# A change to a kernel

A Trainium2 kernel in Tile for eight cores. Each change is traced through the code before it is run; then its result is given, and at the end why.

## The inputs

From the reference program:

~~~python
kernel_name = 'mk_adaln_d1_jaxref_r8_79fd5a'
_drawn_inputs = setup_float32
def setup_float32(seed: int=0):
    np.random.seed(seed)
    _w = jnp.asarray
    def _L0_attn_setup():
        import jax, jax.numpy as jnp
        import numpy as np
        B, S, E = (2, 256, 128)
        H, W_SIZE = (16, 128)
        D = E // H
        key = jax.random.key(0)
        ks = jax.random.split(key, 7)
        std = 1.0 / np.sqrt(E)
        return {'x': jax.random.normal(ks[0], (B, S, E), dtype=jnp.float32), 'Wq': jax.random.normal(ks[1], (E, E), dtype=jnp.float32) * std, 'bq': jax.random.normal(ks[2], (E,), dtype=jnp.float32) * std, 'Wk': jax.random.normal(ks[3], (E, E), dtype=jnp.float32) * std, 'bk': jax.random.normal(ks[4], (E,), dtype=jnp.float32) * std, 'Wv': jax.random.normal(ks[5], (E, E), dtype=jnp.float32) * std, 'bv': jax.random.normal(ks[6], (E,), dtype=jnp.float32) * std}
    _L0_attn_in = _L0_attn_setup()
    def _L0_ffn_setup():
        import jax, jax.numpy as jnp
        import numpy as np
        D_MODEL = 128
        N_EXPERTS = 8
        TOP_K = 2
        FFN_HIDDEN = 4 * D_MODEL
        key = jax.random.key(0)
        ks = jax.random.split(key, 6)
        def xavier(k, shape):
            fan_in, fan_out = (shape[-2], shape[-1])
            lim = jnp.sqrt(6.0 / (fan_in + fan_out))
            return jax.random.uniform(k, shape, jnp.float32, -lim, lim)
        x = jax.random.normal(ks[0], (4, 256, D_MODEL), jnp.float32)
        w_gate = xavier(ks[1], (N_EXPERTS, D_MODEL))
        W1 = xavier(ks[2], (N_EXPERTS, D_MODEL, FFN_HIDDEN))
        b1 = jnp.zeros((N_EXPERTS, FFN_HIDDEN), jnp.float32)
        W2 = xavier(ks[3], (N_EXPERTS, FFN_HIDDEN, D_MODEL))
        b2 = jnp.zeros((N_EXPERTS, D_MODEL), jnp.float32)
        return {'x': x, 'w_gate': w_gate, 'W1': W1, 'b1': b1, 'W2': W2, 'b2': b2}
    _L0_ffn_in = _L0_ffn_setup()
    _L0_c = _w((lambda *s: np.random.randn(*s).astype(np.float32) * 0.05)(32, 128))
    _L0_wmod = _w((lambda *s: np.random.randn(*s).astype(np.float32) * 0.05)(128, 6 * 128) * 128 ** (-0.5))
    _d = {'L0_attn_x': _L0_attn_in['x'], 'L0_attn_Wq': _L0_attn_in['Wq'], 'L0_attn_bq': _L0_attn_in['bq'], 'L0_attn_Wk': _L0_attn_in['Wk'], 'L0_attn_bk': _L0_attn_in['bk'], 'L0_attn_Wv': _L0_attn_in['Wv'], 'L0_attn_bv': _L0_attn_in['bv'], 'L0_ffn_w_gate': _L0_ffn_in['w_gate'], 'L0_ffn_W1': _L0_ffn_in['W1'], 'L0_ffn_b1': _L0_ffn_in['b1'], 'L0_ffn_W2': _L0_ffn_in['W2'], 'L0_ffn_b2': _L0_ffn_in['b2'], 'L0_c': _L0_c, 'L0_wmod': _L0_wmod}
    _x0 = _d['L0_attn_x']
    _d['L0_attn_x'] = jax.random.normal(jax.random.fold_in(jax.random.key(0), 1), (32, 256, 128), dtype=_x0.dtype)
    del _x0
    return _d
def setup_float32(seed=0):
    import zlib
    import numpy as np
    out = dict(_drawn_inputs(seed))
    spreads = {'L0_ffn_b1': (0.0, 0.764), 'L0_ffn_b2': (0.0, 0.611)}
    factors = {'L0_attn_bq': 8.0, 'L0_attn_bk': 8.0, 'L0_attn_bv': 8.0}
    for name, (base, spread) in spreads.items():
        noise = np.random.default_rng([zlib.crc32(name.encode()), seed]).standard_normal(out[name].shape)
        drawn = base * np.exp(spread * noise) if base else spread * noise
        out[name] = jnp.asarray(drawn.astype(out[name].dtype))
    for name, factor in factors.items():
        out[name] = (out[name] * factor).astype(out[name].dtype)
    return out
def setup_inputs():
    return {k: jnp.asarray(v).astype(jnp.bfloat16) for k, v in setup_float32(0).items()}
~~~

## The kernel

This version passes the check below. Parts that the changes do not touch are left out, as marked.

~~~python
import concourse.bass as bass
from concourse import mybir
from concourse.bass import MemoryType
F32 = mybir.dt.float32
BF16 = mybir.dt.bfloat16
I32 = mybir.dt.int32
ALU = mybir.AluOpType
ACTF = mybir.ActivationFunctionType
ENG = mybir.EngineType
AXX = mybir.AxisListType.X
NB = 4
S = 256
E = 128
H = 16
D = 8
NX = 8
HC = 4
SCALE = float(D) ** -0.5
LIMIT = 128
def input_shard_spec():
    shard = ("core_a", "core_b", "hbm")
    return {"L0_attn_x": (shard, None, None), "L0_c": (shard, None)}
def kernel(tc, ins, outs):
    nc = tc.nc
    x, out = ins["L0_attn_x"], outs[0]
# ... lines 26 to 33 stand in the diff
    ):
        xn = cp.tile([128, 2, NB, E], BF16, name="xn")
        xr = cp.tile([128, NB, 2, E], BF16, name="xr")
        c_sb = cp.tile([NB, E], BF16, name="c_sb")
        wq_sb = cp.tile([128, 3, E], BF16, name="wq_sb")
        wmod_sb = cp.tile([128, 6, E], BF16, name="wmod_sb")
        w1_sb = cp.tile([128, NX, 512], BF16, name="w1_sb")
        w2_sb = cp.tile([128, NX * HC, E], BF16, name="w2_sb")
# ... lines 42 to 62 stand in the diff
        warm = cp.tile([128, 512], BF16, name="warm")
# ... lines 64 to 73 stand in the diff
        half8 = cp.tile([128, 8], F32, name="half8")
# ... lines 75 to 84 stand in the diff
        in_s = [True]
        def tps(dtype=F32, shape=(128, 512), name="t"):
            if in_s[0]:
                return ps_s.tile(list(shape), dtype, name=name, tag="s")
            return ps_t.tile(list(shape), dtype, name=name, tag="t")
        def dummy(n, ap):
            for _ in range(n):
                nc.tensor.matmul(ap, warm[:, 0:128], warm[:], start=True, stop=True)
        warm_ps = ps_o.tile([128, 512], F32, name="warm_ps", tag="o")
        dummy(5, warm_ps[:])
        pc = tps(BF16, (128, 8), name="p_c")
        nc.tensor.transpose(pc[:, 0:NB], c_sb[:], ident[0:NB, 0:NB])
        th_ = cp.tile([128, NB], F32, name="th_")
        nc.scalar.activation(th_[:], pc[:, 0:NB], ACTF.Tanh, scale=0.5)
        silu2 = cp.tile([128, NB], BF16, name="silu2")
        def stats2(srcs, tag):
            n = len(srcs)
            st = wp.tile([128, n, 6], F32, name="st", tag="st" + tag)
            mv = wp.tile([128, n, 2], F32, name="mv", tag="mv" + tag)
            rs = wp.tile([128, n], F32, name="rs", tag="rs" + tag)
            for i, s in enumerate(srcs):
                nc.vector.bn_stats(st[:, i, :], s)
            for i in range(n):
                nc.vector.bn_aggr(mv[:, i, :], st[:, i, :])
            nc.vector.tensor_scalar(rs[:], mv[:, :, 1], 1e-5, None, ALU.add)
            return mv, rs
        def rsqrt(rs):
            n = rs.shape[1]
            nc.gpsimd.tensor_tensor(rs[:], rs[:], half8[:, 0:n], ALU.pow)
        def weight_T(i):
            p = tps(BF16, (128, 128), name="p_w")
            nc.tensor.transpose(p[:], wq_sb[:, i, :], ident[:])
# ... lines 117 to 125 stand in the diff
            rsqrt(ln0[k][1])
            if k == 0:
                nc.vector.scalar_tensor_tensor(silu2[:], th_[:], 1.0, pc[:, 0:NB], ALU.add, ALU.mult)
        pm = tps(F32, (128, 6, NB), name="pm")
        for n in range(6):
# ... lines 131 to 146 stand in the diff
        hT = cp.tile([128, NB, S], BF16, name="hT")
        def ln1_z(th, k, mv, rs):
            z = wp.tile([128, 2, E], BF16, name="z1", tag="z1%d" % k)
            for i in range(2):
                nc.vector.tensor_scalar(z[:, i, :], xn[:, th, 2 * k + i, :], mv[:, i, 0:1], rs[:, i : i + 1], ALU.subtract, ALU.mult)
            return z
        def ln1_T(z):
            p = tps(BF16, (128, 2, 128), name="p_z")
            for i in range(2):
                nc.tensor.transpose(p[:, i, :], z[:, i, :], ident[:])
            return p
        def ln1_evac(th, k, p, act):
            for i in range(2):
                b = 2 * k + i
                dst = hT[:, b, th * 128 : th * 128 + 128]
                if act:
                    nc.scalar.activation(dst, p[:, i, :], ACTF.Identity, scale=mod[:, 1, b : b + 1], bias=mod[:, 0, b : b + 1])
                else:
                    nc.vector.tensor_scalar(dst, p[:, i, :], mod[:, 1, b : b + 1], mod[:, 0, b : b + 1], ALU.mult, ALU.add)
# ... lines 166 to 215 stand in the diff
        gates = cp.tile([128, 2, NB, E], F32, name="gates")
# ... lines 217 to 274 stand in the diff
            nc.vector.tensor_tensor(x1[:, bs, :, cols], x1[:, bs, :, cols], xr[:, bs, :, cols], ALU.add)
        def guard(dst):
            rv = recs[:].rearrange("p g x -> p (g x)")
            g1 = wp.tile([128, 128], F32, name="g1_")
            nc.vector.tensor_scalar(g1[:], rv, 1e-30, None, ALU.is_ge)
            g2 = wp.tile([128, 128], F32, name="g2_")
# ... lines 281 to 318 stand in the diff
            mv, rs = stats2([x1[:, c, r, :] for c, r in tiles], "b")
            yield
            rsqrt(rs)
            yield
            z = wp.tile([128, 4, E], BF16, name="z2", tag="z2")
            for i, (c, r) in enumerate(tiles):
                nc.vector.tensor_scalar(z[:, i, :], x1[:, c, r, :], mv[:, i, 0:1], rs[:, i : i + 1], ALU.subtract, ALU.mult)
            yield
            p = tps(BF16, (128, 4, 128), name="p_z2")
            for i in range(4):
                nc.tensor.transpose(p[:, i, :], z[:, i, :], ident[:])
            for i, c in enumerate(cs):
                nc.vector.tensor_scalar(h2T[:, c, :], p[:, 2 * i : 2 * i + 2].rearrange("p a b -> p (a b)"), mod[:, 4, c : c + 1], mod[:, 3, c : c + 1], ALU.mult, ALU.add)
            yield
            pl = tps(F32, (128, 4, NX), name="p_l")
            for i, (c, r) in enumerate(tiles):
                nc.tensor.matmul(pl[:, i, :], h2T[:, c, r * 128 : (r + 1) * 128], wgT[:], start=True, stop=True)
            lg = wp.tile([128, 4, NX], F32, name="lg")
            nc.vector.tensor_copy(lg[:], pl[:])
            m8 = wp.tile([128, 4, 8], F32, name="m8")
# ... lines 339 to 341 left out
            df = wp.tile(sh4, F32, name="df")
            nc.vector.tensor_tensor(df[:], lg[:], m8[:, :, 0:1].to_broadcast(sh4), ALU.subtract)
            sel = wp.tile(sh4, F32, name="sel")
            nc.vector.tensor_tensor(sel[:], lg[:], m8[:, :, 1:2].to_broadcast(sh4), ALU.is_ge)
            yield
            tt = wp.tile(sh4, F32, name="tt")
            nc.scalar.activation(tt[:], df[:], ACTF.Tanh, scale=0.5)
            yield
            den = wp.tile(sh4, F32, name="den")
            nc.vector.tensor_scalar(den[:], tt[:], -1.0, 1.0, ALU.mult, ALU.add)
            nc.vector.reciprocal(den[:], den[:])
            ex = wp.tile(sh4, F32, name="ex")
            nc.vector.scalar_tensor_tensor(ex[:], tt[:], 1.0, den[:], ALU.add, ALU.mult)
            sm = wp.tile([128, 4, 1], F32, name="sm")
            nc.vector.reduce_sum(sm[:], ex[:], axis=AXX)
            nc.vector.reciprocal(sm[:], sm[:])
            nc.vector.tensor_tensor(ex[:], ex[:], sel[:], ALU.mult)
            nc.vector.tensor_tensor(cw[:, cs[0] : cs[1] + 1].rearrange("p a r e -> p (a r) e"), ex[:], sm[:].to_broadcast(sh4), ALU.mult)
            yield
# ... lines 361 to 363 left out
        def small_T():
            p = tps(BF16, (128, 64), name="p_sm")
            nc.tensor.transpose(p[:, 0:32], b1_sb[:], ident[0:32, 0:32])
            nc.tensor.transpose(p[:, 32:40], wg_sb[:], ident[0:NX, 0:NX])
            nc.vector.tensor_copy(smal[:, 0:40], p[:, 0:40])
            nc.vector.tensor_copy(wgT[:], smal[:, 32:40])
        def gate_rows():
            g2 = mod[:, 2::3, :]
            sg = cp.tile([128, 2, NB], F32, name="g_sg")
            nc.vector.tensor_scalar(sg[:], g2, 0.0, 0.5, ALU.is_ge, ALU.subtract)
            ab = cp.tile([128, 2, NB], F32, name="g_ab")
            nc.vector.tensor_tensor(ab[:], g2, sg[:], ALU.mult)
            gc = cp.tile([128, 2, NB], F32, name="g_c")
            nc.vector.tensor_scalar(ab[:], ab[:], 4.0, 0.5, ALU.mult, ALU.max)
            nc.vector.tensor_tensor(gc[:], ab[:], sg[:], ALU.mult)
            hi = cp.tile([128, 2, NB], BF16, name="g_hi")
            nc.vector.tensor_copy(hi[:], gc[:])
            lo = cp.tile([128, 2, NB], BF16, name="g_lo")
            nc.vector.tensor_tensor(lo[:], gc[:], hi[:], ALU.subtract)
            yield
            for i in range(2):
                for hb in range(2):
                    p = tps(F32, (128, 2, 128), name="p_gt")
                    for b in range(2):
                        for k, part in enumerate((hi, lo)):
# ... lines 389 to 398 stand in the diff
            for _, rs in stats:
                rsqrt(rs)
# ... lines 401 to 442 stand in the diff
        nc.gpsimd.memset(obs[0][:, 4 * E : NC0], 1.0)
        accs, pys, gs_of, phs = {}, {}, {}, {}
        def ffn_bias(half):
            cwb = wp.tile([128, 4, NX], BF16, name="cwb")
            nc.vector.tensor_copy(cwb[:], cw[:, 2 * half : 2 * half + 2].rearrange("p a r e -> p (a r) e"))
            pcw = tps(BF16, (128, 512), name="p_cw")
            for t in range(4):
                nc.tensor.transpose(pcw[0:NX, t * 128 : (t + 1) * 128], cwb[:, t, :], ident[:])
            cwT = wp.tile([NX, 512], BF16, name="cwT")
            nc.vector.tensor_copy(cwT[:], pcw[0:NX, :])
            yield
            pb = tps(F32, (128, 4, E), name="p_b")
            for t in range(4):
                nc.tensor.matmul(pb[:, t, :], cwT[:, t * 128 : (t + 1) * 128], b2_sb[:], start=True, stop=True)
            nc.vector.tensor_tensor(accs[half][:], accs[half][:], pb[:], ALU.add)
            yield
        def g1(half, e, hp):
            rhs = h2T[:, 2 * half : 2 * half + 2, :].rearrange("p a b -> p (a b)")
            ph = ps_s.tile([128, 2, 512], F32, name="p_h", tag="s")
            phs[(half, e, hp)] = ph
            for k in range(2):
                hc = hp * 2 + k
                nc.tensor.matmul(ph[:, k, :], w1_sb[:, e, hc * 128 : (hc + 1) * 128], rhs, start=True, stop=True)
        def gelu(half, e, hp):
            ph = phs.pop((half, e, hp))
            for k in range(2):
                hc = hp * 2 + k
                g = gp.tile([128, 512], BF16, name="g")
                nc.scalar.activation(g[:], ph[:, k, :], ACTF.Gelu, bias=b1T[:, e * HC + hc : e * HC + hc + 1])
                gs_of.setdefault((half, e), []).append(g)
        def g2(half, e, part):
            pool, tag = ((ps_o, "o"), (ps_t, "t"))[part]
            py, gs = pool.tile([128, 2, E], F32, name="p_y", tag=tag), gs_of[(half, e)]
            if e == 0 and part == 0:
                accs[half] = wp.tile([128, 4, E], F32, name="acc")
            acc = accs[half]
            for t in (2 * part, 2 * part + 1):
                for hc in range(HC):
                    nc.tensor.matmul(py[:, t % 2, :], gs[hc][:, t * 128 : (t + 1) * 128], w2_sb[:, e * HC + hc, :], start=(hc == 0), stop=(hc == HC - 1))
            for t in (2 * part, 2 * part + 1):
                wcol = cw[:, 2 * half + t // 2, t % 2, e : e + 1]
                if e == 0:
                    nc.vector.tensor_scalar(acc[:, t, :], py[:, t % 2, :], wcol, None, ALU.mult)
                else:
                    nc.vector.scalar_tensor_tensor(acc[:, t, :], py[:, t % 2, :], wcol, acc[:, t, :], ALU.mult, ALU.add)
        def finish_half(half):
            acc = accs[half]
            for bi in range(2):
                av = acc[:, 2 * bi : 2 * bi + 2, :]
                nc.vector.tensor_tensor(av, av, gates[:, 1, half * 2 + bi, :][:, None, :].to_broadcast([128, 2, E]), ALU.mult)
                nc.vector.tensor_tensor(obs[half][:, bi * 256 : bi * 256 + 256].rearrange("p (r e) -> p r e", r=2), av, x1[:, half * 2 + bi], ALU.add)
        ov = out.rearrange("(k h b) (p r) e -> h p k b r e", k=8, h=2, r=2)
        def gather(half):
            ev, iv = everys[half][:], obs[half][:]
            with tc.collective(replica_groups=[list(range(8))], shared_outs=[ev], sems=1) as cc:
                (recv,) = cc.sems
                cc.remote_dma_broadcast_einops(ev, iv, remote_sem=recv, repeat="R p f -> S p R f")
                cc.wait_inc(recv, 16, acquire=[ev])
# ... lines 501 to 507 stand in the diff
        pz = ln1_T(z1)
        dummy(2, warm_alt[:])
# ... lines 510 to 562 stand in the diff
        halfsteps = [(half, e, hp) for half in range(2) for e in range(NX) for hp in range(2)]
        g1(*halfsteps[0])
        pend = []
        for k, (half, e, hp) in enumerate(halfsteps):
            gelu(half, e, hp)
            if k + 1 < len(halfsteps):
                g1(*halfsteps[k + 1])
            if k < 3:
                next(st_post[0], None)
            if k >= 2:
                ph, pe, _ = halfsteps[k - 2]
                g2(ph, pe, hp)
                if pe == NX - 1 and hp == 1:
                    finish_half(ph)
                    gather(ph)
            if 3 <= k:
                next(b0, None)
            if 3 <= k:
                next(post1, None)
            if 20 <= k:
                next(b1, None)
            if k == 30:
                ok8 = wp.tile([128, 1], BF16, name="ok8")
                nc.vector.tensor_reduce(ok8[:], everys[0][:, :, 4 * E], AXX, ALU.min)
                pg = tps(F32, (128, 8), name="p_g")
                nc.tensor.matmul(pg[0:1, 0:1], ok8[:], ones1[:], start=True, stop=True)
                fl = wp.tile([1, 1], I32, name="fl")
# ... lines 590 to 596 left out
        with tc.If(good < LIMIT):
            safe_attention()
            for pr in range(2):
                residual(slice(2 * pr, 2 * pr + 2), slice(0, E))
                for _ in post(pr):
                    pass
            for half in range(2):
                for e in range(NX):
                    gs_of.pop((half, e), None)
# ... lines 606 to 610 left out
                for _ in ffn_bias(half):
# ... lines 612 to 614 left out
~~~

## The check

Each version is built for the chip and then run in the instruction-level simulator with its race detector on. The run must end, and the outputs must be finite and agree with the reference within bounds. A version can fail by a data race, a semaphore race, a deadlock, NaN or inf, wrong values, a read of memory that it has not written, or a refusal by the build. The simulator fills memory that was never written with NaN and refuses most reads of bytes that still belong to an earlier tile. Tile gives a tile its slot at its first write; tiles of one tag take their slots in the order in which the code first writes them, while other ready work may be reordered; a deadlock over slots is found when the kernel is built. The race detector takes semaphore waits and drains, with what follows from them, as order. Queue order serves between TensorE's matmuls and transposes, except in the row-tile case below; on another engine it does not order a compute instruction's write after an earlier compute instruction's read, whatever the distance. It also counts as data races, when nothing orders them, two engines on one PSUM bank and 32-partition quadrant, reads included; two matmuls from different row tiles of one tiling mode into one bank and quadrant; and two Pool instructions in which different Q7 cores both read or both write the same 16 partitions, the cores being counted from each operand's start partition. A wait on an engine's compute instruction covers its earlier compute instructions. Most reads of SBUF or PSUM bytes last written under another tensor's name are refused, padding included.

## Change 1, to the kernel above

~~~diff
--- before.py
+++ after.py
@@ -26,8 +26,9 @@
     with (
         tc.sbuf_pool(name="const", bufs=1) as cp,
         tc.sbuf_pool(name="work", bufs=2) as wp,
-        tc.sbuf_pool(name="probs", bufs=7) as pp,
+        tc.sbuf_pool(name="probs", bufs=12) as pp,
         tc.sbuf_pool(name="gel", bufs=10) as gp,
+        tc.tile_pool(name="dr", bufs=1, space=MemoryType.DRAM) as dp,
         tc.psum_pool(name="ps_s", bufs=3) as ps_s,
         tc.psum_pool(name="ps_o", bufs=1) as ps_o,
         tc.psum_pool(name="ps_t", bufs=1) as ps_t,
@@ -42,21 +43,21 @@
         b1_sb = cp.tile([NX * HC, 128], BF16, name="b1_sb")
         b2_sb = cp.tile([NX, E], BF16, name="b2_sb")
         wg_sb = cp.tile([NX, E], BF16, name="wg_sb")
-        b16 = cp.tile([16, 3, D], BF16, name="b16")
+        bq16 = cp.tile([16, D], BF16, name="bq16")
+        bk4 = cp.tile([4, 32], BF16, name="bk4")
+        bv1 = cp.tile([1, E], BF16, name="bv1")
         xv = x.rearrange("b (i p) e -> i p b e", p=128)
         nc.sync.dma_start(out=xn[:, 0], in_=xv[0])
         nc.scalar.dma_start(out=c_sb[:], in_=ins["L0_c"][:, :])
         nc.scalar.dma_start(out=wmod_sb[:], in_=ins["L0_wmod"].rearrange("k (n e) -> k n e", n=6))
-        for i, n in ((1, "k"), (0, "q"), (2, "v")):
-            nc.sync.dma_start(out=b16[:, i, :], in_=ins["L0_attn_b" + n].rearrange("(g d) -> g d", d=D))
+        for i, n, t in ((1, "k", bk4), (0, "q", bq16), (2, "v", bv1)):
+            nc.sync.dma_start(out=t[:], in_=ins["L0_attn_b" + n].rearrange("(g d) -> g d", d=t.shape[1]))
             nc.sync.dma_start(out=wq_sb[:, i, :], in_=ins["L0_attn_W" + n][:, :])
         nc.sync.dma_start(out=xn[:, 1], in_=xv[1])
         nc.sync.dma_start(out=xr[:], in_=x.rearrange("b (p r) e -> p b r e", r=2))
         nc.sync.dma_start(out=wg_sb[:], in_=ins["L0_ffn_w_gate"][:, :])
         nc.sync.dma_start(out=b1_sb[:], in_=ins["L0_ffn_b1"].rearrange("e (h p) -> (e h) p", p=128))
         nc.sync.dma_start(out=b2_sb[:], in_=ins["L0_ffn_b2"][:, :])
-        nc.sync.dma_start(out=w1_sb[:], in_=ins["L0_ffn_W1"].rearrange("e d h -> d e h"))
-        nc.sync.dma_start(out=w2_sb[:], in_=ins["L0_ffn_W2"].rearrange("e (h p) d -> p (e h) d", p=128))
         ident = cp.tile([128, 128], BF16, name="ident")
         nc.gpsimd.memset(ident[:], 0.0)
         nc.gpsimd.affine_select(out=ident[:], in_=ident[:], pattern=[[-1, 128]], compare_op=ALU.not_equal, fill=1.0, base=0, channel_multiplier=1)
@@ -64,10 +65,8 @@
         nc.vector.memset(warm[:], 0.0)
         scr = cp.tile([128, 1], F32, name="scr")
         nc.scalar.activation(scr[:], warm[:, 0:1], ACTF.Exp)
-        wpad = cp.tile([128, 3, 16, 32], BF16, name="wpad")
-        nc.vector.memset(wpad[:], 0.0)
-        bpad = cp.tile([16, 3, 4, 32], BF16, name="bpad")
-        nc.vector.memset(bpad[:], 0.0)
+        wqr = cp.tile([128, 16, 4, D], BF16, name="wqr")
+        wkv = cp.tile([128, 2, E], BF16, name="wkv")
         e16 = cp.tile([16, 16, 64], BF16, name="e16")
         nc.vector.memset(e16[:], 0.0)
         nc.gpsimd.affine_select(out=e16[:], in_=e16[:], pattern=[[-1, 16], [0, 64]], compare_op=ALU.not_equal, fill=1.0, base=0, channel_multiplier=1)
@@ -75,10 +74,16 @@
         nc.vector.memset(half8[:], -0.5)
         ones1 = cp.tile([128, 1], BF16, name="ones1")
         nc.vector.memset(ones1[:], 1.0)
-        vT = cp.tile([128, S, H], BF16, name="vT")
         qT = cp.tile([128, S, H], BF16, name="qT")
         kT = cp.tile([128, S, H], BF16, name="kT")
-        v_sb = cp.tile([128, NB, H, 2, 9], BF16, name="v_sb")
+        v_sb = [cp.tile([128, NB, 8, 2, 32], BF16, name="v_sb%d" % i) for i in range(2)]
+        for t in v_sb:
+            nc.vector.memset(t[:], 0.0)
+            nc.vector.memset(t[:, :, :, :, 8:9], 1.0)
+        ones_r = cp.tile([1, 128], BF16, name="ones_r")
+        nc.vector.memset(ones_r[:], 1.0)
+        mask4 = cp.tile([128, 4], F32, name="mask4")
+        nc.vector.tensor_reduce(mask4[:], ident[:].rearrange("p (c g d) -> p g c d", c=4, d=D), mybir.AxisListType.XY, ALU.add)
         m01 = cp.tile([128, 2, S], F32, name="m01")
         ms = tc.manual_schedule(engines={ENG.PE, ENG.Activation, ENG.DVE, ENG.Pool})
         ms.__enter__()
@@ -117,9 +122,9 @@
             return p
         dummy(3, warm_ps[:])
         pk = weight_T(1)
-        nc.scalar.copy(wpad[:, 1, :, 0:D], pk[:].rearrange("p (g d) -> p g d", d=D))
+        nc.scalar.copy(wkv[:, 0], pk[:])
         pq = weight_T(0)
-        nc.scalar.copy(wpad[:, 0, :, 0:D], pq[:].rearrange("p (g d) -> p g d", d=D))
+        nc.scalar.copy(wqr[:], pq[:].rearrange("p (g d) -> p g d", d=D)[:, :, None, :].to_broadcast([128, 16, 4, D]))
         ln0 = []
         for k in range(2):
             ln0.append(stats2([xn[:, 0, b, :] for b in (2 * k, 2 * k + 1)], "a%d" % k))
@@ -131,16 +136,20 @@
             nc.tensor.matmul(pm[:, n, :], wmod_sb[:, n, :], silu2[:], start=True, stop=True)
         dummy(2, warm_ps[:])
         mod = cp.tile([128, 6, NB], F32, name="mod")
-        bsp = cp.tile([128, 3, 16], F32, name="bsp")
-        def bias_pad(i):
-            nc.vector.tensor_copy(bpad[:, i, :, 0:D], b16[:, i, :][:, None, :].to_broadcast([16, 4, D]))
+        bsp = cp.tile([128, 16], F32, name="bsp")
+        bkd = cp.tile([128, 4], F32, name="bkd")
+        bqp = cp.tile([16, 16, D], BF16, name="bqp")
+        bkp = cp.tile([4, 4, 32], BF16, name="bkp")
+        def bias_pad():
+            nc.vector.tensor_copy(bqp[:], bq16[:][:, None, :].to_broadcast([16, 16, D]))
+            nc.vector.tensor_copy(bkp[:], bk4[:][:, None, :].to_broadcast([4, 4, 32]))
         def bias_setup():
-            pbs = tps(F32, (128, 3, 16), name="p_bs")
-            for i in (0, 1, 2):
-                nc.tensor.matmul(pbs[:, i, :], bpad[:, i].rearrange("g c d -> g (c d)"), ident[0:16, 0:16], start=True, stop=True)
-            nc.vector.tensor_copy(bsp[:], pbs[:])
+            pbs = tps(F32, (128, 32), name="p_bs")
+            nc.tensor.matmul(pbs[:, 0:4], bkp[:].rearrange("g c d -> g (c d)"), ident[0:4, 0:4], start=True, stop=True)
+            nc.tensor.matmul(pbs[:, 16:32], bqp[:].rearrange("g c d -> g (c d)"), ident[0:16, 0:16], start=True, stop=True)
+            nc.vector.tensor_copy(bkd[:], pbs[:, 0:4])
+            nc.vector.tensor_copy(bsp[:], pbs[:, 16:32])
         def late_consts():
-            nc.gpsimd.memset(v_sb[:, :, :, :, 8:9], 1.0)
             nc.gpsimd.memset(m01[:], 1.0)
             nc.gpsimd.affine_select(out=m01[:], in_=m01[:], pattern=[[-1, 2], [1, S]], compare_op=ALU.is_ge, fill=0.0, base=128, channel_multiplier=-2)
             nc.gpsimd.affine_select(out=m01[:], in_=m01[:], pattern=[[1, 2], [-1, S]], compare_op=ALU.is_gt, fill=0.0, base=128, channel_multiplier=2)
@@ -166,50 +175,57 @@
         z0 = ln1_z(0, 0, *ln0[0])
         nc.vector.tensor_scalar(mod[:], pm[:], 0.5, None, ALU.mult)
         nc.vector.tensor_scalar(mod[:, 1::3, :], mod[:, 1::3, :], 1.0, None, ALU.add)
-        bias_pad(1)
+        bias_pad()
         z1 = ln1_z(0, 1, *ln0[1])
-        bias_pad(0)
-        bias_pad(2)
         in_s[0] = False
         warm_alt = ps_s.tile([128, 512], F32, name="warm_alt", tag="s")
-        pk0 = [ps_t.tile([128, 8, 64], F32, name="p_k0", tag="t"), ps_o.tile([128, 8, 64], F32, name="p_k1", tag="o")]
+        pq0 = [ps_t.tile([128, 8, 64], F32, name="p_q0", tag="t"), ps_o.tile([128, 8, 64], F32, name="p_q1", tag="o")]
         in_s[0] = True
-        QKV = (qT, kT, vT)
-        def spread_mm(p, i, tq, gh, first):
+        def rows(ch, q):
+            if ch < 2:
+                return hT[:, q, ch * 64 : ch * 64 + 64]
+            return hT[:, 2 * (ch - 2) + q % 2, 128 + (q // 2) * 64 : 192 + (q // 2) * 64]
+        def bias_mm(p, gh):
+            for c in range(4):
+                nc.tensor.matmul(p[32 * c : 32 * c + 32].rearrange("p g t -> p (g t)"), bqp[:, 0:4].rearrange("g c d -> g (c d)"), e16[:, gh * 8 : gh * 8 + 8, :].rearrange("p g t -> p (g t)"), start=True, stop=False)
+        def q_mm(p, ch, gh, first):
             for gi in range(8):
-                for c in range(NB):
-                    nc.tensor.matmul(p[32 * c : 32 * c + 32, gi, :], wpad[:, i, gh * 8 + gi, :], hT[:, c, tq * 64 : tq * 64 + 64], start=first, stop=first or gi == 7)
-        def bias_mm(p, i, gh):
-            for c in range(NB):
-                nc.tensor.matmul(p[32 * c : 32 * c + 32].rearrange("p g t -> p (g t)"), bpad[:, i, c, :], e16[:, gh * 8 : gh * 8 + 8, :].rearrange("p g t -> p (g t)"), start=True, stop=False)
-        def spread_out(p, i, tq, gh, eng):
-            dst = QKV[i][:, tq * 64 : tq * 64 + 64, gh * 8 : gh * 8 + 8].rearrange("p t g -> p g t")
-            if eng == "a":
+                for q in range(4):
+                    nc.tensor.matmul(p[32 * q : 32 * q + 32, gi, :], wqr[:, gh * 8 + gi].rearrange("p a d -> p (a d)"), rows(ch, q), start=first, stop=first or gi == 7)
+        def q_out(p, ch, gh, act):
+            dst = qT[:, ch * 64 : ch * 64 + 64, gh * 8 : gh * 8 + 8].rearrange("p t g -> p g t")
+            if act:
                 nc.scalar.copy(dst, p)
             else:
-                nc.vector.tensor_tensor(dst, p, bsp[:, i, gh * 8 : gh * 8 + 8][:, :, None].to_broadcast([128, 8, 64]), ALU.add)
-        def spread(i, tq, gh, eng="v"):
-            p = tps(F32, (128, 8, 64), name="p_sp")
-            if eng == "a":
-                bias_mm(p, i, gh)
-            spread_mm(p, i, tq, gh, eng != "a")
-            spread_out(p[:], i, tq, gh, eng)
-        def v_heads(tq):
-            pv = tps(F32, (128, 256), name="p_v")
-            for k in range(8):
-                h, jb = tq * 4 + k // 2, k % 2
-                nc.tensor.matmul(
-                    pv[:, k * 32 : (k + 1) * 32],
-                    vT[:, h * 16 + jb * 8 : h * 16 + jb * 8 + 8, :].rearrange("p t g -> p (t g)"),
-                    ident[:].rearrange("p (c x) -> p c x", c=4)[:, :, 0:8],
-                    start=True, stop=True,
-                )
-            nc.vector.tensor_copy(
-                v_sb[:, :, tq * 4 : tq * 4 + 4, :, 0:8].rearrange("p c h j d -> p c (h j) d"),
-                pv[:].rearrange("p (k c d) -> p c k d", c=4, d=8),
-            )
+                nc.vector.tensor_tensor(dst, p, bsp[:, gh * 8 : gh * 8 + 8][:, :, None].to_broadcast([128, 8, 64]), ALU.add)
+        def q_chunk(ch, gh):
+            p = tps(F32, (128, 8, 64), name="p_q")
+            q_mm(p, ch, gh, True)
+            q_out(p[:], ch, gh, False)
+        def k_chunk(ch):
+            p = tps(F32, (128, 4, 64), name="p_k")
+            for G in range(4):
+                for q in range(4):
+                    nc.tensor.matmul(p[32 * q : 32 * q + 32, G, :], wkv[:, 0, G * 32 : G * 32 + 32], rows(ch, q), start=True, stop=True)
+            for G in range(4):
+                nc.vector.scalar_tensor_tensor(
+                    kT[:, ch * 64 : ch * 64 + 64, G * 4 : G * 4 + 4], p[:, G, :, None].to_broadcast([128, 64, 4]), bkd[:, G : G + 1],
+                    mask4[:][:, None, :].to_broadcast([128, 64, 4]), ALU.add, ALU.mult)
+        v_dr = [dp.tile([NB, 128, E], BF16, name="v_dr%d" % i) for i in range(2)]
+        v_nat = [cp.tile([128, NB, E], BF16, name="v_nat%d" % i) for i in range(2)]
+        def v_proj(th, act):
+            p = tps(F32, (128, NB, E), name="p_v")
+            nc.tensor.matmul(p[:], ones_r[:], bv1[:][:, None, :].to_broadcast([1, NB, E]), start=True, stop=False)
+            for c in range(NB):
+                nc.tensor.matmul(p[:, c, :], hT[:, c, th * 128 : th * 128 + 128], wkv[:, 1], start=False, stop=c == NB - 1)
+            if act:
+                nc.scalar.copy(v_nat[th][:], p[:])
+            else:
+                nc.vector.tensor_copy(v_nat[th][:], p[:])
+            nc.sync.dma_start(out=v_dr[th][:].rearrange("c t e -> t c e"), in_=v_nat[th][:])
+            nc.sync.dma_start(out=v_sb[th][:].rearrange("p c k j x -> p (c k j) x")[:, :, 0:D], in_=v_dr[th][:].rearrange("c (k t) (g d) -> (t g) (c k) d", t=8, d=D))
         at = cp.tile([128, NB, 2, E], F32, name="at")
-        recs = cp.tile([128, 4, 32], F32, name="recs")
+        recs = cp.tile([128, 8, 16], F32, name="recs")
         x1 = cp.tile([128, NB, 2, E], F32, name="x1")
         h2T = cp.tile([128, NB, S], BF16, name="h2T")
         cw = cp.tile([128, NB, 2, NX], F32, name="cw")
@@ -217,58 +233,70 @@
         qv = qT[:].rearrange("p t g -> p (t g)")
         kv = kT[:].rearrange("p t g -> p (t g)")
         one_reg = nc.gpsimd.to_reg(1.0)
-        units = [(pr, 0, h) for h in range(8) for pr in range(2)] + [(pr, 1, h) for pr in range(2) for h in range(8, 16)]
-        st_ps, st_P, st_o, st_post = {}, {}, {}, []
-        def emit_qk(us, warmer=0):
-            for u in us:
+        NS = 16
+        st_ps, st_P, st_post = {}, {}, []
+        def emit_qk(s):
+            for u in (2 * s, 2 * s + 1):
                 st_ps[u] = ps_s.tile([128, 2, 2, S], F32, name="s_ps", tag="s")
-            if warmer:
-                nc.tensor.matmul(st_ps[us[0]][:].rearrange("p a b c -> p (a b c)")[:, 0:warmer], warm[:, 0:128], warm[:, 0:warmer], start=True, stop=True)
             for jb in range(2):
-                for u in us:
-                    pr, th, h = units[u]
-                    for ci in range(2):
-                        c = pr * 2 + ci
-                        nc.tensor.matmul(
-                            st_ps[u][:, ci, jb, :],
-                            kv[32 * c : 32 * c + 32, h * 256 + jb * 128 : h * 256 + jb * 128 + 128],
-                            qv[32 * c : 32 * c + 32, h * 256 : h * 256 + 256],
-                            start=True, stop=True,
-                        )
+                for q in range(4):
+                    nc.tensor.matmul(
+                        st_ps[2 * s + q // 2][:, q % 2, jb, :],
+                        kv[32 * q : 32 * q + 32, s * 256 + jb * 128 : s * 256 + jb * 128 + 128],
+                        qv[32 * q : 32 * q + 32, s * 256 : s * 256 + 256],
+                        start=True, stop=True,
+                    )
         def emit_exp(u):
             P = pp.tile([128, 2, 2, S], BF16, name="P")
             st_P[u] = P
             nc.scalar.activation(P[:], st_ps.pop(u)[:], ACTF.Exp, scale=SCALE)
             nc.gpsimd.affine_select(out=P[:, :, 0, 128:256], in_=P[:, :, 0, 128:256], pattern=[[0, 2], [-1, 128]], compare_op=ALU.is_ge, fill=one_reg, base=0, channel_multiplier=1)
             nc.gpsimd.affine_select(out=P[:, :, 1, 0:128], in_=P[:, :, 1, 0:128], pattern=[[0, 2], [1, 128]], compare_op=ALU.is_gt, fill=one_reg, base=0, channel_multiplier=-1)
-        def group_of(u):
-            pr, th, h = units[u]
-            return h // 4 if th == 0 else 2 + pr
-        def emit_pv(u):
-            pr, th, h = units[u]
-            g = group_of(u)
-            if u == 0 or group_of(u - 1) != g:
-                o = ps_o.tile([128, 288], F32, name="o_ps", tag="o")
-                st_o[g] = o[:].rearrange("p (x h d) -> p x h d", x=8 if th == 0 else 4, d=9)
-            o = st_o[g]
-            hh = h % 4 if th == 0 else h % 8
-            P = st_P.pop(u)
-            Pv = P[:].rearrange("p c j (i r) -> p c j r i", r=2)
-            for ci in range(2):
-                for r in range(2):
-                    x = 4 * (pr if th == 0 else 0) + 2 * ci + r
-                    for jb in range(2):
-                        nc.tensor.matmul(o[:, x, hh, :], Pv[:, ci, jb, r, :], v_sb[:, pr * 2 + ci, h, jb, :], start=(jb == 0), stop=(jb == 1))
-            if u + 1 == len(units) or group_of(u + 1) != g:
-                n, nh = (8, 4) if th == 0 else (4, 8)
-                rec = recs[:, g].rearrange("p (x h) -> p x h", x=n)
-                nc.vector.reciprocal(rec, o[:, :, :, 8])
-                cols = slice(g * 32, g * 32 + 32) if th == 0 else slice(64, 128)
-                bs = slice(0, 4) if th == 0 else slice(2 * pr, 2 * pr + 2)
-                nc.vector.tensor_tensor(
-                    at[:, bs, :, cols].rearrange("p c r (h d) -> p (c r) h d", d=D),
-                    o[:, :, :, 0:8], rec[:, :, :, None].to_broadcast([128, n, nh, D]), ALU.mult)
-                residual(bs, cols)
+        def v_of(s, q, jb):
+            if s < 8:
+                return v_sb[0][:, q, s, jb, :]
+            pr, k = (s - 8) // 4, s % 4
+            return v_sb[1][:, 2 * pr + q % 2, 4 * (q // 2) + k, jb, :]
+        oo_of, oT_of = {}, {}
+        def emit_pv(s):
+            if s % 2 == 0:
+                oo_of[s // 2] = ps_o.tile([128, 512], F32, name="o_ps", tag="o")
+            o = oo_of[s // 2]
+            for jb in range(2):
+                for q in range(4):
+                    nc.tensor.matmul(o[32 * q : 32 * q + 32, 0:256], v_of(s, q, jb), st_P[2 * s + q // 2][:, q % 2, jb, :], start=(jb == 0), stop=(jb == 1))
+            for u in (2 * s, 2 * s + 1):
+                st_P.pop(u)
+            oT = wp.tile([128, 256], BF16, name="oT")
+            nc.vector.tensor_copy(oT[:], o[:, 0:256])
+            oT_of[s] = oT
+        sel9 = ident[:].rearrange("p (q x) -> p q x", q=4)[:, :, 0:9]
+        def emit_t(s):
+            oT, g = oT_of.pop(s), s // 2
+            o = oo_of[g][:, 256:400].rearrange("p (t q r d) -> p t q r d", t=2, q=4, r=2)
+            for r in range(2):
+                nc.tensor.matmul(o[:, s % 2, :, r, :], oT[:, r::2], sel9, start=True, stop=True)
+            if s % 2 == 0:
+                return
+            rec = recs[:, g].rearrange("p (t q r) -> p t q r", t=2, q=4)
+            nc.vector.reciprocal(rec, o[:, :, :, :, 8])
+            for t in range(2):
+                h0 = s - 1 + t
+                if s < 8:
+                    dst = at[:, :, :, h0 * D : h0 * D + D].rearrange("p c r d -> p (c r) d")
+                    src, rc, sh = o[:, t].rearrange("p q r d -> p (q r) d"), rec[:, t].rearrange("p q r -> p (q r)"), [128, 8, D]
+                    nc.vector.tensor_tensor(dst, src[:, :, 0:8], rc[:, :, None].to_broadcast(sh), ALU.mult)
+                else:
+                    pr, k = (h0 - 8) // 4, h0 % 4
+                    dst = at[:, 2 * pr : 2 * pr + 2, :, 64:128].rearrange("p c r (hh k d) -> p hh (c r) k d", hh=2, d=D)[:, :, :, k, :]
+                    src, rc = o[:, t].rearrange("p (hh c) r d -> p hh (c r) d", hh=2), rec[:, t].rearrange("p (hh c) r -> p hh (c r)", hh=2)
+                    nc.vector.tensor_tensor(dst, src[:, :, :, 0:8], rc[:, :, :, None].to_broadcast([128, 2, 4, D]), ALU.mult)
+            if s % 4 == 3:
+                if s < 8:
+                    residual(slice(0, 4), slice((s // 4) * 32, (s // 4) * 32 + 32))
+                else:
+                    pr = (s - 8) // 4
+                    residual(slice(2 * pr, 2 * pr + 2), slice(64, 128))
         def residual(bs, cols):
             n, nb = cols.stop - cols.start, bs.stop - bs.start
             nc.vector.tensor_tensor(x1[:, bs, :, cols], at[:, bs, :, cols], gates[:, 0, bs, cols][:, :, None, :].to_broadcast([128, nb, 2, n]), ALU.mult)
@@ -281,38 +309,44 @@
             nc.vector.scalar_tensor_tensor(g2[:], rv, 1e20, g1[:], ALU.is_le, ALU.mult)
             nc.vector.tensor_reduce(dst, g2[:], AXX, ALU.min)
         def safe_attention():
-            with tc.For_i(0, H, 1) as h:
-                qs = wp.tile([128, S], BF16, name="qs")
-                nc.vector.tensor_copy(qs[:], qv[:, bass.ds(h * 256, 256)])
-                ks = wp.tile([128, S], BF16, name="ks")
-                nc.vector.tensor_copy(ks[:], kv[:, bass.ds(h * 256, 256)])
-                vs = wp.tile([128, NB, 1, 2, 9], BF16, name="vs")
-                nc.vector.tensor_copy(vs[:], v_sb[:, :, bass.ds(h, 1), :, :])
-                for c in range(NB):
-                    s = tps(F32, (128, 2, S), name="f_s")
-                    for r in range(2):
-                        nc.tensor.matmul(s[:, r, :], qs[32 * c : 32 * c + D, r::2], ks[32 * c : 32 * c + D, :], start=True, stop=True)
-                    sm = wp.tile([128, 2, S], F32, name="f_sm")
-                    nc.vector.tensor_tensor(sm[:], s[:], m01[:], ALU.mult)
-                    nm = wp.tile([128, 2], F32, name="f_nm")
-                    nc.vector.reduce_max(nm[:], sm[:], axis=AXX)
-                    nc.vector.tensor_scalar(nm[:], nm[:], -SCALE, None, ALU.mult)
-                    Pf = wp.tile([128, 2, S], BF16, name="f_P")
-                    for r in range(2):
-                        nc.scalar.activation(Pf[:, r, :], sm[:, r, :], ACTF.Exp, bias=nm[:, r : r + 1], scale=SCALE)
-                    pt = tps(BF16, (128, 2, 2, 128), name="f_pt")
-                    for r in range(2):
-                        for jb in range(2):
-                            nc.tensor.transpose(pt[:, r, jb, :], Pf[:, r, jb * 128 : jb * 128 + 128], ident[:])
-                    PT = wp.tile([128, 2, 2, 128], BF16, name="f_PT")
-                    nc.vector.tensor_copy(PT[:], pt[:])
-                    po = tps(F32, (128, 2, 16), name="f_o")
-                    for r in range(2):
-                        for jb in range(2):
-                            nc.tensor.matmul(po[:, r, 0:9], PT[:, r, jb, :], vs[:, c, 0, jb, :], start=(jb == 0), stop=(jb == 1))
-                    fr = wp.tile([128, 2, 1], F32, name="f_r")
-                    nc.vector.reciprocal(fr[:], po[:, :, 8:9])
-                    nc.vector.tensor_tensor(at[:, c, :, bass.ds(h * 8, 8)], po[:, :, 0:8], fr[:].to_broadcast([128, 2, D]), ALU.mult)
+            for s0, n in ((0, 8), (8, 4), (12, 4)):
+                with tc.For_i(0, n, 1) as k:
+                    qs = wp.tile([128, S], BF16, name="qs")
+                    nc.vector.tensor_copy(qs[:], qv[:, bass.ds(k * 256 + s0 * 256, 256)])
+                    ks = wp.tile([128, S], BF16, name="ks")
+                    nc.vector.tensor_copy(ks[:], kv[:, bass.ds(k * 256 + s0 * 256, 256)])
+                    for q in range(4):
+                        if s0 == 0:
+                            c, vv, h8 = q, v_sb[0][:, q : q + 1, bass.ds(k, 1)], k * 8
+                        else:
+                            c, hh = (s0 - 8) // 2 + q % 2, q // 2
+                            vv, h8 = v_sb[1][:, c : c + 1, bass.ds(k + 4 * hh, 1)], k * 8 + (64 + 32 * hh)
+                        vs = wp.tile([128, 1, 1, 2, 32], BF16, name="vs")
+                        nc.vector.tensor_copy(vs[:], vv)
+                        s = tps(F32, (128, 2, S), name="f_s")
+                        for r in range(2):
+                            nc.tensor.matmul(s[:, r, :], qs[32 * q : 32 * q + 32, r::2], ks[32 * q : 32 * q + 32, :], start=True, stop=True)
+                        sm = wp.tile([128, 2, S], F32, name="f_sm")
+                        nc.vector.tensor_tensor(sm[:], s[:], m01[:], ALU.mult)
+                        nm = wp.tile([128, 2], F32, name="f_nm")
+                        nc.vector.reduce_max(nm[:], sm[:], axis=AXX)
+                        nc.vector.tensor_scalar(nm[:], nm[:], -SCALE, None, ALU.mult)
+                        Pf = wp.tile([128, 2, S], BF16, name="f_P")
+                        for r in range(2):
+                            nc.scalar.activation(Pf[:, r, :], sm[:, r, :], ACTF.Exp, bias=nm[:, r : r + 1], scale=SCALE)
+                        pt = tps(BF16, (128, 2, 2, 128), name="f_pt")
+                        for r in range(2):
+                            for jb in range(2):
+                                nc.tensor.transpose(pt[:, r, jb, :], Pf[:, r, jb * 128 : jb * 128 + 128], ident[:])
+                        PT = wp.tile([128, 2, 2, 128], BF16, name="f_PT")
+                        nc.vector.tensor_copy(PT[:], pt[:])
+                        po = tps(F32, (128, 2, 16), name="f_o")
+                        for r in range(2):
+                            for jb in range(2):
+                                nc.tensor.matmul(po[:, r, 0:9], PT[:, r, jb, :], vs[:, 0, 0, jb, 0:9], start=(jb == 0), stop=(jb == 1))
+                        fr = wp.tile([128, 2, 1], F32, name="f_r")
+                        nc.vector.reciprocal(fr[:], po[:, :, 8:9])
+                        nc.vector.tensor_tensor(at[:, c, :, bass.ds(h8, 8)], po[:, :, 0:8], fr[:].to_broadcast([128, 2, D]), ALU.mult)
         def post(pr):
             cs = (2 * pr, 2 * pr + 1)
             tiles = [(c, r) for c in cs for r in range(2)]
@@ -389,10 +423,6 @@
                             nc.tensor.matmul(p[:, b, :], part[:, i, 2 * hb + b : 2 * hb + b + 1].to_broadcast([128, 128]), ident[:], start=(k == 0), stop=(k == 1))
                     nc.vector.tensor_copy(gates[:, i, 2 * hb : 2 * hb + 2], p[:])
                     yield
-        vdone = set()
-        def vh(tq):
-            v_heads(tq)
-            vdone.add(tq)
         def ln_th1():
             stats = [stats2([xn[:, 1, b, :] for b in (2 * k, 2 * k + 1)], "a%d" % k) for k in range(2)]
             yield
@@ -401,42 +431,31 @@
             yield
             zs = [ln1_z(1, k, *stats[k]) for k in range(2)]
             yield
-            for k in range(2):
-                ln1_evac(1, k, ln1_T(zs[k]), False)
-            yield
-        def pair(i, tq):
-            def f():
-                for gh in range(2):
-                    spread(i, tq, gh)
-            return f
+            ln1_evac(1, 0, ln1_T(zs[0]), False)
+            yield
+            ln1_evac(1, 1, ln1_T(zs[1]), False)
+            yield
         l1, gr = ln_th1(), gate_rows()
+        def nx(g):
+            return lambda: next(g)
+        def big_weights():
+            nc.sync.dma_start(out=w1_sb[:], in_=ins["L0_ffn_W1"].rearrange("e d h -> d e h"))
+            nc.sync.dma_start(out=w2_sb[:], in_=ins["L0_ffn_W2"].rearrange("e (h p) d -> p (e h) d", p=128))
         bg = {
-            0: [lambda: spread(2, 0, 1), lambda: next(l1)],
-            1: [lambda: vh(0), lambda: next(l1)],
-            2: [lambda: next(l1), lambda: spread(1, 1, 0)],
-            3: [lambda: next(l1)],
-            4: [lambda: spread(1, 1, 1)],
-            5: [lambda: spread(0, 1, 0), lambda: next(gr)],
-            6: [lambda: spread(0, 1, 1)],
-            7: [lambda: next(gr), lambda: spread(2, 1, 0)],
-            8: [lambda: next(gr), lambda: spread(2, 1, 1)],
-            9: [lambda: vh(1), lambda: spread(1, 2, 0)],
-            10: [lambda: spread(1, 2, 1)],
-            11: [lambda: spread(0, 2, 0)],
-            12: [lambda: spread(0, 2, 1)],
-            13: [lambda: spread(1, 3, 0)],
-            14: [lambda: spread(1, 3, 1)],
-            15: [lambda: spread(0, 3, 0)],
-            16: [lambda: spread(0, 3, 1), lambda: spread(2, 2, 0)],
-            17: [lambda: spread(2, 2, 1)],
-            18: [lambda: vh(2)],
-            19: [lambda: spread(2, 3, 0)],
-            20: [lambda: spread(2, 3, 1)],
-            21: [lambda: vh(3)],
-            22: [small_T],
-            23: [lambda: next(gr)],
-            24: [lambda: next(gr)],
+            0: [lambda: k_chunk(1), nx(l1)],
+            1: [nx(l1), lambda: q_chunk(1, 0), nx(l1)],
+            2: [lambda: q_chunk(1, 1)],
+            3: [nx(l1), nx(l1), lambda: v_proj(1, False), big_weights],
+            4: [lambda: k_chunk(2), nx(gr)],
+            5: [lambda: q_chunk(2, 0)],
+            6: [lambda: q_chunk(2, 1), nx(gr), nx(gr)],
+            7: [small_T],
+            8: [lambda: k_chunk(3)],
+            9: [lambda: q_chunk(3, 0)],
+            10: [lambda: q_chunk(3, 1)],
+            11: [nx(gr), nx(gr)],
         }
+        pv_at = {3: [0], 4: [1], 5: [2], 6: [3], 7: [4, 5], 8: [6], 9: [7], 10: [8], 11: [9], 12: [10, 11], 13: [12], 14: [13], 15: [14]}
         NC0 = 4 * E + 2
         obs = [cp.tile([128, NC0 if hf == 0 else 4 * E], BF16, name="ob%d" % hf) for hf in range(2)]
         everys = [cp.tile([128, 8, NC0 if hf == 0 else 4 * E], BF16, name="every%d" % hf) for hf in range(2)]
@@ -501,7 +520,7 @@
             for b in range(2):
                 nc.sync.dma_start(out=ov[half][:, :, b].rearrange("p k r e -> p k (r e)"), in_=everys[half][:, :, b * 256 : b * 256 + 256])
         for gh in range(2):
-            bias_mm(pk0[gh], 1, gh)
+            bias_mm(pq0[gh], gh)
         pz = ln1_T(z0)
         dummy(1, warm_alt[:])
         ln1_evac(0, 0, pz, True)
@@ -510,53 +529,37 @@
         ln1_evac(0, 1, pz, False)
         bias_setup()
         pvw = weight_T(2)
-        nc.scalar.copy(wpad[:, 2, :, 0:D], pvw[:].rearrange("p (g d) -> p g d", d=D))
+        nc.scalar.copy(wkv[:, 1], pvw[:])
+        k_chunk(0)
         for gh in range(2):
-            spread_mm(pk0[gh], 1, 0, gh, False)
-            spread_out(pk0[gh][:], 1, 0, gh, "a")
-            pq0 = ps_s.tile([128, 8, 64], F32, name="p_q0", tag="s")
-            spread_mm(pq0, 0, 0, gh, True)
-            spread_out(pq0[:], 0, 0, gh, "v")
-        spread(2, 0, 0)
+            q_mm(pq0[gh], 0, gh, False)
+            q_out(pq0[gh][:], 0, gh, True)
+        v_proj(0, True)
         late_consts()
         in_s[0] = False
-        pd = ps_o.tile([128, 512], F32, name="warm_o", tag="o")
-        dummy(3, pd[:])
-        emit_qk((0, 1), 512)
-        dummy(2, pd[:])
-        NU = len(units)
-        pvn = 0
-        def pv_upto(lim):
-            nonlocal pvn
-            while pvn <= lim and units[pvn][2] // 4 in vdone:
-                emit_pv(pvn)
-                pvn += 1
-        for u in range(NU):
-            emit_exp(u)
-            if u < 15:
-                if u % 2 == 1:
-                    emit_qk((u + 1, u + 2), 512)
-            elif u == 15:
-                emit_qk((16,))
-                emit_qk((17,))
-            elif u + 2 < NU:
-                emit_qk((u + 2,), 512)
-            if u < 17:
-                if u % 2 == 1:
-                    pv_upto(u - 2)
-            elif u == 24:
-                pv_upto(23)
-            else:
-                pv_upto(u - 2)
-            for f in bg.get(u, ()):
+        emit_qk(0)
+        tq = []
+        for s in range(NS):
+            emit_exp(2 * s)
+            emit_exp(2 * s + 1)
+            if s + 1 < NS:
+                emit_qk(s + 1)
+            for v in pv_at.get(s, ()):
+                if tq:
+                    emit_t(tq.pop())
+                emit_pv(v)
+                tq.append(v)
+            for f in bg.get(s, ()):
                 f()
-            if u >= 26:
+            if s >= 13:
                 if not st_post:
                     st_post.append(post(0))
                 next(st_post[0], None)
-        while pvn < NU:
-            emit_pv(pvn)
-            pvn += 1
+        for v in (15,):
+            emit_t(tq.pop())
+            emit_pv(v)
+            tq.append(v)
+        emit_t(tq.pop())
         in_s[0] = True
         guard(obs[0][:, 4 * E : 4 * E + 1])
         b0, b1, post1 = ffn_bias(0), ffn_bias(1), post(1)
~~~

### Trace

1. The hunks in order.
   - Pools: `probs` goes from 7 to 12 buffers, and a DRAM pool `dr` is added.
   - Loads: `b16` becomes `bq16`, `bk4`, `bv1`; the `w1_sb`/`w2_sb` DMAs move to `big_weights`.
   - Constants: `wpad`, `bpad`, `vT` leave; `wqr`, `wkv`, two `v_sb`, `ones_r`, `mask4` enter.
   - Biases: `bsp`, `bkd`, `bqp`, `bkp`, and `p_bs` as [128,32].
   - Projections: `pq0` in tags t and o, `q_mm`, `k_chunk`, `v_proj` with `v_dr` and `v_nat`; `recs` becomes [128,8,16].
   - Attention: 16 stages, `emit_qk`, `emit_pv` into `o_ps[:, 0:256]`, `emit_t` into columns 256:400.
   - `safe_attention` in three loops; `vdone` and `pair` go; the `bg` and `pv_at` tables are new.
   - Main loop: 16 stages in place of 32 units, with `post(0)` advanced under `if s >= 13`.

2. Is the space enough? `wpad`, `bpad`, `vT` and the old `v_sb` free 3072 + 768 + 8192 + 2304 bytes. Twelve P tiles add 5 x 2048, `v_sb` 2 x 4096, and the small tiles about 5 KiB. Growth is under 10 KiB, so no sum is taken. PSUM is 3 x 2 banks plus 1 plus 1 = 8.

3. Are the masks and biases right? `mask4` reduces `ident` viewed with p = c*32 + g*8 + d over c and d, so `mask4[p, g]` is 1 where (p//8)%4 == g. `bkd[32c+x, G]` is bk[32G+x] and `bsp[p, g]` is bq[8g + p%8]. `wqr` repeats each group's 8 columns four times, and `k_chunk` writes `kT` with (p + bkd) * mask. The 32-row product therefore keeps only the 8 rows of k's own group against a repeated q. The `scalar_tensor_tensor` has one PSUM tensor input, and all operands start at partition 0. This closes.

4. Do row tiles share a bank in `emit_qk`? The output is `st_ps[2 * s + q // 2][:, q % 2, jb, :]`; each q%2 is 512 fp32, one whole bank. Four row tiles use four banks. In `k_chunk`, `q_mm` and `emit_pv`, K is 128 and the output starts at 32q, so these are column tiles in separate quadrants.

5. Can `start=True` in `emit_pv` clear another open group? For jb = 0 the four q write four quadrants, and jb = 1 adds in each. The Trainium skill's PSUM page says a first matmul clears bits over the bank and the quadrants it writes, and that groups in different quadrants are independent. `emit_t` comes after jb = 1, so no group is open. Its results stay as data when the odd stage's `emit_pv` clears bits. In `v_proj` the K = 1 bias matmul sets all 512 columns, then four matmuls add.

6. Is the V round trip laid out correctly? `v_dr` as `(t g) (c k) d` gives strides 8, 1024, 1, with counts 128, 64, 8. The destination `(c k j)` is 4*16 = 64, with k = 16 splitting into head and jb. Row p is token t*16+g within jb's eight tokens, as the keys in `kv` are. Columns 8 and 9:32 come from the DVE memsets. The second DMA reads the DRAM tile that the first writes, which is a tracked dependency. For s = 9, q = 3: batch 1, head index 4+1 = 5, and `rows(2, 3)` is batch 1 from token 192, heads 12..15; s = 9 is head 13 = 8+5. These agree.

7. Do the `o_ps` slots run out? At stage 3 `pv_at` gives 0; at stage 4 `emit_t(0)`, `emit_pv(1)`; at stage 5 `emit_t(1)`, then `emit_pv(2)` takes a new tile. All accessors of the old tile precede it. At most 8 P tiles are live against 12, for example at stage 3 u = 0..7. `emit_qk(1)` needs the slot of u = 0, whose exp is already emitted. No cycle appears.

8. Do the background tables supply data in time? `emit_qk(4)` is at s = 3; `k_chunk(1)` and `q_chunk(1, *)` run at 0 to 2. `emit_qk(8)` is at 7; chunk 2 is at 4 to 6. `emit_qk(12)` is at 11; chunk 3 is at 8 to 10. `hT`'s second half is complete at stage 3 before `v_proj(1)`. `residual` for s = 3 is first called in `emit_t(3)` at stage 7, after two gate steps at 6. The generator counts are 5 for `gr` and 5 for `l1`. These close.

9. Is `post(0)` far enough advanced when its results are used? The old loop ran it under `if u >= 26` for u = 26..31, six steps. The new loop has
   `if s >= 13:` ... `next(st_post[0], None)`
   for s = 13, 14, 15: three steps. From the printed body, step 1 runs `stats2` to the first `yield`; step 2 runs `rsqrt(rs)`; step 3 writes `z` and yields. Only step 4 does the transposes and
   `nc.vector.tensor_scalar(h2T[:, c, :], p[:, 2 * i : 2 * i + 2]...`.

10. Is there another step before the use? After the stage loop come `emit_t(14)`, `emit_pv(15)`, `emit_t(15)`, `in_s[0] = True`, `guard(...)`, and `b0, b1, post1 = ...`, which only creates generators. Then the unchanged lines
    `g1(*halfsteps[0])`
    follow, with `rhs = h2T[:, 2 * half : 2 * half + 2, :]` for half 0. The first extra `next(st_post[0], None)` is inside the halfstep loop at k = 0, after `g1` for halfstep 0 and also after `g1(*halfsteps[1])`. So two pairs of FFN matmuls read `h2T[:, 0:2]` before the instruction that writes it is traced.

11. Could another line write `h2T` earlier? It is created as `h2T = cp.tile([128, NB, S], BF16, name="h2T")`; the only writer among the printed lines is `post`. The omitted lines 339 to 341 lie after that write in `post`; 361 to 363 stand after it in the text, and are taken not to write `h2T`. Dependencies follow code order, so the later write becomes a write after these reads and cannot feed them. In the old count, step 4 fell at u = 29 and the same `g1` was correct.

12. Is there a second effect? `cw` for half 0 is written in at least the seventh step. The steps are 3 in the stages plus k = 0, 1, 2, so at most six before `g2(0, 0, 0)` at k = 2 reads `cw[:, 0, 0, 0:1]`. That read also lacks its write, as does `ffn_bias(0)`, whose first step at k = 3 copies `cw[:, 0:2]`. These come later than `h2T`.

13. Could `safe_attention` interfere? Its operands are 32 rows at 32q, each q with its own `f_s` tile, and `vs` copies the 32-column block. The columns are k*8 + 64 + 32*hh. Nothing is wrong there, and it would run only after the first read.

14. The attention rewrite closes in layout, banks and slots. The fault is in the hand-off: halving the stages left `post(0)` at three steps instead of six. It is certain on every schedule, and the first thing met is the `g1` matmul on `h2T`, a tile not yet written. The forecast is a read of memory that was never written, before any NaN could spread to an output.

Verdict before the run: it reads memory that it has not written, or goes out of bounds (chance of passing: 3 in 100).

### Result

The version read memory that it had not written, or went out of bounds.

~~~text
concourse.bass_interp.WorkerFailure: Worker process crashed during simulation: 1 (exit code 1), 2 (exit code 1), 3 (exit code 1), 4 (exit code 1), 5 (exit code 1), 6 (exit code 1), 7 (exit code 1), 8 (exit code 1)
Worker 1 raised RuntimeError: Attempt to read data for sbuf tensor h2T_253 (id: 55) accessed memory that's uninitialized
(The other workers' errors are in this exception's `raised`, and on stderr.)
~~~

## Trying a fix

Steps 9 and 10 found it: `h2T_253` is the tile `h2T`, read uninitialized by `g1`; all eight workers crashed. Step 12's late `cw` is the same slip. A repair must restore six advances, and they can start only at s = 13, after `emit_t(11)` completes `x1[:, 0:2]`.

~~~diff
--- before.py
+++ after.py
@@ -555,5 +555,6 @@
                 if not st_post:
                     st_post.append(post(0))
-                next(st_post[0], None)
+                for _ in range(2):
+                    next(st_post[0], None)
         for v in (15,):
             emit_t(tq.pop())
~~~

Two advances at each of s = 13, 14, 15 make six: `h2T` is written in the fourth, at s = 14, and `cw` in the seventh, at k = 0, before `g2` reads it at k = 2. `wgT` dates from stage 7. No tile is added; `p_z2` and `p_l` use tag t, free of background work by then. The remaining risk is a hidden fault, chiefly the bf16 rounding in `oT` of numerators and denominators, which could move a routing choice. Chance of passing: 80 in 100.

The patched version passed the check.

The pass confirms that the missing advances were the fault and that no other one stops the check; the patched version was not run on a chip. The patch cures the order and keeps the whole change. "A repair must restore six advances" is stricter than the printed reads require: by the printed `yield` lines, four before `g1` would serve, since three more by k = 2 make the seven that `cw` needs. That count rests on left-out lines 339 to 341 and 361 to 363 holding neither a further `yield` before the `cw` write nor a later step that is needed. The missing steps could also stand after the stage loop, before `g1(*halfsteps[0])` (not run).

## Why change 1 failed

Tile takes dependencies in code order, so a write traced after a read can only wait for that read and never feeds it. A generator's instructions are traced only when `next` reaches them. Before the change `if u >= 26:` gave six advances, u = 26 to 31, which put the fourth ahead of `g1` and left the seventh for k = 0.

A chip would be expected to give wrong values: in the same order the matmuls would take whatever bytes SBUF held there (not run).

The trace in hindsight. The forecast was right. Steps 9 and 10 decided it, with three advances against the four needed. Step 5 holds on a recount. Step 13 gives the columns of the second and third loops only; the first uses `k * 8`. Step 12's second fault was real in the code: 3 + 3 = 6 advances before a read that needs at least seven. The patched version lacks it, with 6 + 3 = 9. Step 11 leans on left-out lines 339 to 341 and 361 to 363, but the message settles that some bytes of `h2T` were unwritten when read. The pass of the patched version settles the doubts of steps 2 to 8 for the simulator, as far as this run reaches them.

To carry over. When a loop that advances a generator is given fewer trips, recount the `next` calls made before each consumer and compare them with the `yield` after which the consumed tile is written.
